# A change to a kernel

A Trainium2 kernel in raw Bass. Each change is traced through the code before it is run; then its result is given, and at the end why.

## The inputs

From the reference program:

~~~python
kernel_name = 'mk_conv_seq_d2_conv_nchw256_r2_c8f706'
~~~

The reference program's inputs, by name, type and shape:

~~~text
x: float32 [4, 128, 32, 32]
L0_conv_tm1_w: float32 [4, 128, 3, 3]
L0_conv_tm1_b: float32 [4]
L0_conv_tr1_w: float32 [2, 128, 3, 3]
L0_conv_tr1_b: float32 [2]
L0_conv_dcn1_w: float32 [128, 128, 3, 3]
L0_conv_bn1_g: float32 [128]
L0_conv_bn1_b: float32 [128]
L0_conv_tm2_w: float32 [4, 128, 3, 3]
L0_conv_tm2_b: float32 [4]
L0_conv_tr2_w: float32 [2, 128, 3, 3]
L0_conv_tr2_b: float32 [2]
L0_conv_dcn2_w: float32 [128, 128, 3, 3]
L0_conv_bn2_g: float32 [128]
L0_conv_bn2_b: float32 [128]
L1_conv_wq: float32 [16, 128]
L1_conv_bq: float32 [16]
L1_conv_wk: float32 [16, 128]
L1_conv_bk: float32 [16]
L1_conv_wv: float32 [128, 128]
L1_conv_bv: float32 [128]
L1_conv_gamma: float32 []
~~~

## The kernel

This version passes the check below. Parts that the changes do not touch are left out, as marked.

~~~python
import concourse.bass as bass
from concourse import mybir
from contextlib import ExitStack
def deform_resblock_attention(nc, x, tm_w, tm_b, tr_w, tr_b, dcn_w, bn_g, bn_b,
                              wq, bq, wk, bk, wv, bv, gamma, out, tables):
    f32, i32, bf16 = mybir.dt.float32, mybir.dt.int32, mybir.dt.bfloat16
    ALU, ACT, AX = mybir.AluOpType, mybir.ActivationFunctionType, mybir.AxisListType
    N, C, H, W = x.shape
    HW = H * W
    PIX = N * HW
    P = 128
    assert N * W == P and C == P
    KH = 3
    TAPS = KH * KH
    NOFF = 6
    BANK = 512
    TS = HW // P
    TROWS = P // W
    GTILES = BANK // P
    IGROUPS = TS // GTILES
    GROUPS = N * IGROUPS
    GT = TAPS * GTILES
    ITILES = IGROUPS * GT
    TILES = GROUPS * GT
    DENSE_FROM = TAPS // 2
    DENSE = [2] * GROUPS
    MOST = max(DENSE)
    GATHER = [[k for k in range(TAPS) if not DENSE_FROM <= k < DENSE_FROM + d] for d in DENSE]
    STEPS = [len(taps) for taps in GATHER]
    FIRST = [sum(STEPS[:g]) for g in range(GROUPS + 1)]
    BLOCKS = [(g, s) for g in range(GROUPS) for s in range(STEPS[g])]
    NB = len(BLOCKS)
    TAP0 = [sum(DENSE[:g]) for g in range(GROUPS + 1)]
    NT = TAP0[GROUPS]
    QT = TS
    CORNERS = [(0, 0), (0, 1), (1, 0), (1, 1)]
    UNITS = 4
    V_RING = 4
    ST_RING = 6
    SEL_RING = 3
    PARTS = 3
    HK = PARTS * W
    ROUND = 12582912.0
    REACH = P - W
    BN_EPS = 1e-5
    D = wq.shape[0]
    LAYERS = 2
    BV = LAYERS * NOFF
    GAM = BV + C
    ROWLEN = GAM + 1
    Q_PARTS = "hhmmhl"
    K_PARTS = "hmhmlh"
    STACK = len(Q_PARTS) * D
    KROWS = STACK + 3
    with ExitStack() as ctx:
        def sb(name, shape, dt=f32):
            return ctx.enter_context(nc.sbuf_tensor(name, shape, dt))
        def sem(name):
            return ctx.enter_context(nc.semaphore(name))
        X = sb("X", [P, PIX])
        A = [sb(f"A{l}", [P, PIX]) for l in range(LAYERS)]
        XN = [X, A[1]]
        XT = sb("XT", [P, PIX // P, C])
        ZS = sb("ZS", [P, KH, TS, KH * NOFF])
        US = sb("US", [P, TS, KH, NOFF])
        OFT = sb("OFT", [P, N, TS, NOFF])
# ... lines 67 to 78 left out
        pos = sb("pos", [P, 2, TILES])
# ... lines 80 to 85 left out
        G = sb("G", [P, UNITS, GTILES, 4 * C])
        grid_wi = sb("grid_wi", [P, W], i32)
        grid_w = sb("grid_w", [P, W])
        HP = sb("HP", [P, 2, MOST * GTILES, 2, PARTS, W], bf16)
        HS = sb("HS", [HK, 2, MOST, 2, BANK], bf16)
        SEL = sb("SEL", [P, QT + 1, P], bf16)
        ST = sb("ST", [P, ST_RING, BANK])
        CTD = sb("CTD", [P, BANK])
        V = sb("V", [P, V_RING, GTILES, C])
        U = sb("U", [P, V_RING, GTILES, C])
        CT = sb("CT", [P, 2, BANK])
# ... lines 97 to 128 left out
        HX = stack_tail[:, 0:2 * BANK].rearrange("p (r k) -> p r k", r=2)
        HATS = MOST * GTILES * 2 * W
        hatf, hatr = [stack_tail[:, 2 * BANK + j * HATS:2 * BANK + (j + 1) * HATS]
                      .rearrange("p (t a w) -> p t a w", a=2, w=W) for j in range(2)]
        F = A[1]
        probs = A[0][:].rearrange("p (r k) -> p r k", r=4)
        PRING = 4
# ... lines 136 to 140 left out
        OUT = gflat[:, 6 * HW:7 * HW].rearrange("p (b k) -> p b k", b=2)
        seli = gflat[:, 0:(QT + 1) * P].bitcast(i32).rearrange("p (q j) -> p q j", j=P)
        bank = [ctx.enter_context(nc.psum_tensor(f"bank{i}", [P, BANK], f32))[:] for i in range(2)]
        pair = [ctx.enter_context(nc.psum_tensor(f"pair{i}", [P, 2 * BANK], f32)) for i in range(3)]
# ... lines 145 to 174 left out
        off_pe = sem("off_pe")
        off_ready = sem("off_ready")
        dve_step = sem("dve_step")
        rows_ready = sem("rows_ready")
        wgt_ready = sem("wgt_ready")
        table_out = [[sem(f"table_out{l}_{n}") for n in range(N)] for l in range(LAYERS)]
# ... lines 181 to 200 left out
        resid_ready = sem("resid_ready")
        stack_ready = sem("stack_ready")
        keymax_full = sem("keymax_full")
        keymax_free = sem("keymax_free")
        score_full = sem("score_full")
        max_split = sem("max_split")
        stack_full = sem("stack_full")
        expd = sem("expd")
        weighed = sem("weighed")
        einv_ready = sem("einv_ready")
        y_ready = sem("y_ready")
        y_act = sem("y_act")
        out_ready = sem("out_ready")
        out_dma = [sem(f"out_dma{i}") for i in range(2)]
        sel_ready = sem("sel_ready")
        hats_full = [sem(f"hats_full{l}") for l in range(LAYERS)]
        hats_rest = [sem(f"hats_rest{l}") for l in range(LAYERS)]
        hats_high = [sem(f"hats_high{l}") for l in range(LAYERS)]
        hats_mid = [sem(f"hats_mid{l}") for l in range(LAYERS)]
        hats_ready = [sem(f"hats_ready{l}") for l in range(LAYERS)]
        hats_turned = [sem(f"hats_turned{l}") for l in range(LAYERS)]
        hs_ready = [sem(f"hs_ready{l}") for l in range(LAYERS)]
        hx_mm = [sem(f"hx_mm{l}") for l in range(LAYERS)]
        hx_ready = [sem(f"hx_ready{l}") for l in range(LAYERS)]
        hy_mm = [sem(f"hy_mm{l}") for l in range(LAYERS)]
        st_ready = [sem(f"st_ready{l}") for l in range(LAYERS)]
        dense_mm = [sem(f"dense_mm{l}") for l in range(LAYERS)]
        dense_cp = [sem(f"dense_cp{l}") for l in range(LAYERS)]
        dense_conv = [sem(f"dense_conv{l}") for l in range(LAYERS)]
        CONSTS = 1 + KH + 7
        SMALL = 2 * LAYERS + 9
        TABLE_AT = [0] + [(n - 1) * HW for n in range(1, N)]
        FILLS = 2 * 2
        MASKS = sum(p != "h" for p in Q_PARTS + K_PARTS) + (Q_PARTS + K_PARTS).count("l")
        def tile_cols(l, n, t):
            return XN[l][:, n * HW + t * P:n * HW + (t + 1) * P]
        AHEAD = 2
        TURN_AT = {n: 2 + 2 * (n - AHEAD) for n in range(AHEAD, N)}
        SUMS_AT = {n: TURN_AT[N - 1] + 2 + 3 * (n - AHEAD) for n in range(AHEAD, N)}
        TURN_FIRST = {at: n for n, at in TURN_AT.items()}
        TURN_SECOND = {at + 1: n for n, at in TURN_AT.items()}
        PRODUCTS = {at: n for n, at in SUMS_AT.items()}
        SUM_X = {at + 1: n for n, at in SUMS_AT.items()}
        SUM_Y = {at + 2: n for n, at in SUMS_AT.items()}
        RELU = {at - 2: n for n, at in TURN_AT.items()}
        POSITIONS = max(SUM_Y) + 1
        WEIGHTS = {6: 1, POSITIONS + 1: 2, POSITIONS + 3: 3}
        LATE_SETUP = {POSITIONS + 1 + i: 4 + i for i in range(4)}
        SETUPS = 8
        assert POSITIONS < FIRST[3] and max(WEIGHTS) + 3 < FIRST[4]
        ROWS = [[2, 3, 3, 3, 3, 2] if g == 0 else [2, 2, 2, 2, 3, 3, 2] for g in range(GROUPS)]
        USED = {}
        for g in range(GROUPS):
            assert sum(ROWS[g]) == QT * DENSE[g]
            for at, count in enumerate(ROWS[g]):
                done = sum(ROWS[g][:at])
                USED[FIRST[g] - (g > 0) + at] = [(g, y) for y in range(done, done + count)]
        TAP_DONE = {i: (g, y // QT) for i, rows in USED.items() for g, y in rows if y % QT == QT - 1}
        def hat_op(i):
            g, s = BLOCKS[i]
            if g + 1 == GROUPS:
                return None
            return ({2: ("turn", 0), 3: ("spread", 0), 4: ("turn", 1), 6: ("spread", 1)} if g == 0 else
                    {0: ("turn", 0), 2: ("spread", 0), 4: ("turn", 1), 6: ("spread", 1)}).get(s)
        def hats_step(i):
            if i < 2:
                return 1, {0: "split", 1: "last"}[i]
            g, s = BLOCKS[i]
            if g + 2 >= GROUPS:
                return None, None
            return g + 2, {2: "first", 4: "split", 6: "last"}.get(s)
        def casts_step(i):
            if i < 2:
                return 1, {0: "top", 1: "middle"}[i]
            g, s = BLOCKS[i]
            if g + 2 >= GROUPS:
                return None, None
            return g + 2, {3: "top", 5: "middle"}.get(s)
        def turn_acc(n, half):
            return xt_acc[half] if n < AHEAD else job_acc
        def z_acc(n):
            return (hat_acc if n < AHEAD else job_acc)[:, 0:TS * TAPS * NOFF]
        def setup_acc(i):
            return pair[0][:, BANK:2 * BANK] if i < 4 else job_acc
        def block_tile(i):
            g, s = BLOCKS[i]
            return g * GT + GATHER[g][s] * GTILES
        def gathers(l, i):
            return 16 * (l * len(range(i % UNITS, NB, UNITS)) + i // UNITS + 1)
        SLOTS = range(-1, N)
        SLOT_MAX = {0: (0, 1), 1: (2, 3), 2: (4,), 3: (5,), 4: (6,), 5: (7,)}
        FIRST_MAX = {0: (0, 1), 1: (2, 3), 2: (4, 5), 3: (6, 7)}
        SECOND_MAX = {0: (0,), 1: (1, 2), 2: (3,), 3: (4, 5), 4: (6,), 5: (7,)}
        FIRST_MISC = {i: (job,) for i, job in enumerate((("q", 0), ("q", 1), ("k", 0), ("k", 1)))}
        SLOT_MISC = {0: (("q", 0), ("q", 1)), 1: (("k", 0),), 2: (("k", 1),), 3: (("y", 0),),
                     4: (("y", 1),), 5: (("v", 0),), 6: (("v", 1),)}
        MAX_BY_SLOT = {-1: FIRST_MAX, 0: SECOND_MAX}
        def slot_max(s, step):
            return MAX_BY_SLOT.get(s, SLOT_MAX).get(step, ())
        def split_step(s):
            return max(MAX_BY_SLOT.get(s, SLOT_MAX))
        def next_scores(s):
            return split_step(s) + 2 if s < 0 else TS - 1
        def misc_jobs(s, step):
            for what, half in (FIRST_MISC if s < 0 else SLOT_MISC).get(step, ()):
                n = s + {"q": 2, "k": 2, "v": 1, "y": -1}[what]
                if 0 <= n < N and (what != "v" or s >= 0):
                    yield what, n, half
        FIRST_JOBS = [(what, 0, half) for what in "qkv" for half in range(2)]
        LAST_JOBS = [("y", N - 1, half) for half in range(2)]
        JOBS = FIRST_JOBS + [j for s in SLOTS for step in range(TS) for j in misc_jobs(s, step)] + LAST_JOBS
        JOB = {job: i for i, job in enumerate(JOBS)}
        OWN_BANK = {}
        for half in range(2):
            OWN_BANK["q", 0, half] = pair[1][:, half * BANK:(half + 1) * BANK]
            OWN_BANK["k", 0, half] = pair[0][:, half * BANK:(half + 1) * BANK]
            OWN_BANK["v", 0, half] = out_acc[half][:]
        for what in "qk":
            OWN_BANK[what, 1, 0] = out_acc[2][:]
        OWN_BANK["y", N - 1, 1] = pair[1][:, 0:BANK]
        def job_bank(job):
            return OWN_BANK[job] if job in OWN_BANK else misc[:]
        def misc_uses(job):
            uses = JOB[job] - len(FIRST_JOBS)
            return uses - 1 if uses < 4 or job == LAST_JOBS[1] else uses
        YD = 2 * 3
        def out_tile(t):
            return out_acc[t // 3][:, (t % 3) * (C + 1):(t % 3 + 1) * (C + 1)]
        def keymax_pair(n, t):
            return pair[t % 2 if n == 0 else 0]
        block = ctx.enter_context(nc.Block())
        @block.sync
        def _(sp):
            def load_image(n):
                sp.dma_start(X[:, n * HW:(n + 1) * HW], x[n].rearrange("c h w -> c (h w)")).then_inc(x_in[n], 16)
            def load_dcn(m):
                sp.dma_start(dcn_nat[m][:], dcn_w[m].rearrange("o c i j -> o (c i j)")).then_inc(dcnw_in[m], 16)
            def write_table(l, n):
                sp.wait_ge(xt_dve, l * N + n + 1)
                sp.wait_ge(xt_act, l * N + n + 1)
                for s, (dy, dx) in enumerate(CORNERS):
                    first = TABLE_AT[n] + W + 1 - (dy * W + dx)
                    sp.dma_start(tables[min(n, 1)][first:first + HW, s * C:(s + 1) * C].rearrange("(t p) c -> p t c", p=P),
                                 XT[:, n * TS:(n + 1) * TS, :]).then_inc(table_out[l][n], 16)
# ... lines 345 to 366 left out
            for j, b in enumerate((bq, bk)):
                sp.dma_start(cols_row[:, j, :].rearrange("a (b d) -> a b d", d=D),
                             b.rearrange("(a u d) -> a u d", a=1, u=1)
                             .broadcast_to([1, len(Q_PARTS), D])).then_inc(small_in, 16)
            for j, w in enumerate((wq, wk, wv)):
                sp.dma_start(qkv_nat[0:w.shape[0], j, :], w).then_inc(small_in, 16)
# ... lines 373 to 385 left out
        def _(pool):
# ... lines 387 to 405 left out
            for l in range(LAYERS):
                pool.wait_ge(fill_out, 16 * FILLS)
                for i, (g, s) in enumerate(BLOCKS):
                    n = g // IGROUPS
                    if s == 0 and g % IGROUPS == 0:
                        pool.wait_ge(rows_ready, 3 * l + min(n, AHEAD) + 1)
                        for m in range(n, N if n else 1):
                            pool.wait_ge(table_out[l][m], 16 * 4)
# ... lines 414 to 429 left out
        def _(act):
# ... lines 431 to 436 left out
            for l in range(LAYERS):
                def relu_input(n):
                    if l:
                        own = slice(n * HW, (n + 1) * HW)
                        act.activation(XN[1][:, own], A[0][:, own], ACT.Relu, bias=bn_shift,
                                       scale=bn_scale).then_inc(xn_ready, 1)
                def z_copy(n):
                    act.wait_ge(z_pe, l * N + n + 1)
                    act.copy(ZS[:].rearrange("p x t j -> p t x j"),
                             z_acc(n).rearrange("p (t x j) -> p t x j", t=TS, x=KH)).then_inc(z_act, 1)
                def u_copy(n):
                    act.wait_ge(u_pe, l * N + n + 1)
                    act.copy(US[:].rearrange("p t y j -> p (t y j)"), u_acc).then_inc(u_act, 1)
                def xt_copy(n):
                    act.wait_ge(xt_pe, 2 * (l * N + n) + 2)
                    if l:
                        act.wait_ge(table_out[0][n], 16 * 4)
                    act.copy(XT[:, n * TS + 4:(n + 1) * TS, :], turn_acc(n, 1)[:]).then_inc(xt_act, 1)
                def setup(i):
# ... lines 456 to 459 left out
                    elif i < 7:
                        m, third = divmod(i - 1, 3)
                        k0, k1 = (0, 4, 8, 9)[third:third + 2]
                        act.copy(dcn_T[m][:, k0:k1, :].rearrange("p k o -> p (k o)"), setup_acc(i)[:, 0:(k1 - k0) * P])
                    else:
                        act.copy(off_T[1][:], setup_acc(i)[:, 0:TAPS * NOFF])
                        act.copy(rowb[:, NOFF:ROWLEN], setup_acc(i)[:, 128:128 + ROWLEN - NOFF])
                        act.copy(wv_T[:], setup_acc(i)[:, 384:512])
                        act.copy(cols[:], setup_acc(i)[0:STACK, 60:66])
                        for j in range(2):
                            at = 320 + j * 32
                            act.copy(qk_T[:, j, :].rearrange("p (b d) -> p b d", d=D),
                                     setup_acc(i)[:, at:at + D].unsqueeze(1).broadcast_to([P, len(Q_PARTS), D]))
                    act.drain().then_inc(setup_cp, 1)
                if l:
                    act.wait_ge(norm_ready, 1)
                    act.wait_ge(acc_cp[0], GROUPS)
                relu_input(0)
                if l == 0:
# ... lines 479 to 482 left out
                    for i in range(1, 4):
                        setup(i)
                else:
                    xt_copy(0)
                    z_copy(0)
                    u_copy(0)
                for n in range(1, AHEAD):
                    relu_input(n)
                    xt_copy(n)
                    z_copy(n)
                    u_copy(n)
                def scale(i, rows):
                    if rows[0] == 0 and i >= V_RING:
                        act.wait_ge(turned[l], i - V_RING + 1)
                    for r in rows:
                        tile = block_tile(i) + r
                        act.wait_ge(gathered[i % UNITS][r], gathers(l, i))
                        act.activation(V[:, i % V_RING, r, :], G[:, i % UNITS, r, 0:C], ACT.Copy,
                                       scale=wgt[:, tile:tile + 1, 0])
                        act.activation(U[:, i % V_RING, r, :], G[:, i % UNITS, r, 3 * C:4 * C], ACT.Copy,
                                       scale=wgt[:, tile:tile + 1, 3]).then_inc(scaled[l], 1)
                def hats_top(g):
                    act.wait_ge(hats_full[l], g + 1)
                    if g >= 2:
                        act.wait_ge(hats_turned[l], TAP0[g - 1])
                    tiles = DENSE[g] * GTILES
                    act.copy(HP[:, g % 2, 0:tiles, :, 0, :].rearrange("p t a w -> p (t a) w"),
                             hatf[:, 0:tiles].rearrange("p t a w -> p (t a) w")).then_inc(hats_high[l], 1)
                def hats_middle(g):
                    act.wait_ge(hats_rest[l], g + 1)
                    tiles = DENSE[g] * GTILES
                    act.copy(HP[:, g % 2, 0:tiles, :, 1, :].rearrange("p t a w -> p (t a) w"),
                             hatr[:, 0:tiles].rearrange("p t a w -> p (t a) w")).then_inc(hats_mid[l], 1)
                def hats_copy(g, j):
                    act.wait_ge(hats_turned[l], TAP0[g] + j + 1)
                    act.copy(HS[:, g % 2, j, :, :].rearrange("q a p -> q (a p)"),
                             hat_acc.bitcast(bf16)[0:HK, :]).then_inc(hs_ready[l], 1)
                def column_copy(g, j):
                    d = TAP0[g] + j
                    act.wait_ge(hx_mm[l], d + 1)
                    if d >= 2:
                        act.wait_ge(st_ready[l], QT * (d - 1))
                    act.copy(HX[:, d % 2, :], hat_acc).then_inc(hx_ready[l], 1)
                def dense_copy(g, j):
                    d = TAP0[g] + j
                    act.wait_ge(dense_mm[l], QT * (d + 1))
                    if d:
                        act.wait_ge(dense_conv[l], d)
                    act.copy(CTD[:], dense_acc).then_inc(dense_cp[l], 1)
                def group_copy(g):
                    act.wait_ge(conv_mm[l], FIRST[g + 1])
                    act.copy(A[l][:, g * BANK:(g + 1) * BANK], conv_acc).then_inc(acc_cp[l], 1)
                hats_top(0)
                hats_middle(0)
                hats_copy(0, 0)
                column_copy(0, 0)
                act.wait_ge(wgt_ready, l * N + 1)
                scale(0, range(GTILES))
                hats_copy(0, 1)
                column_copy(0, 1)
                scale(1, range(GTILES))
                scale(2, range(GTILES))
                for i, (g, s) in enumerate(BLOCKS):
                    act.wait_ge(turned[l], i + 1)
                    if i >= 2:
                        act.wait_ge(conv_mm[l], i - 1)
                    act.copy(CT[:, i % 2, :], turn_bank).then_inc(turned_cp[l], 1)
                    if i + 3 < NB:
                        if BLOCKS[i + 3][1] == 0 and BLOCKS[i + 3][0] % IGROUPS == 0:
                            act.wait_ge(wgt_ready, l * N + BLOCKS[i + 3][0] // IGROUPS + 1)
                        scale(i + 3, range(0, GTILES // 2))
                    if i and hat_op(i - 1):
                        what, j = hat_op(i - 1)
                        (hats_copy if what == "turn" else column_copy)(BLOCKS[i - 1][0] + 1, j)
                    if i + 3 < NB:
                        scale(i + 3, range(GTILES // 2, GTILES))
                    if i in TAP_DONE:
                        dense_copy(*TAP_DONE[i])
                    if s == 0 and g:
                        group_copy(g - 1)
                    made, what = casts_step(i)
                    if what == "top":
                        hats_top(made)
                    if what == "middle":
                        hats_middle(made)
                    if i in TURN_SECOND:
                        xt_copy(TURN_SECOND[i])
                    if i in PRODUCTS:
                        z_copy(PRODUCTS[i])
                    if i in SUM_X:
                        u_copy(SUM_X[i])
                    if i in RELU:
                        relu_input(RELU[i])
                    if l == 0 and i in LATE_SETUP:
                        setup(LATE_SETUP[i])
                group_copy(GROUPS - 1)
                act.wait_ge(var_ready, l + 1)
                act.sqrt(root, veps).then_inc(root_ready, 1)
            act.activation(warm[:], ones[:, 0:1], ACT.Exp)
            act.wait_ge(norm_ready, 2)
            def relu(n):
                for half in range(2):
                    own = slice(n * HW + half * BANK, n * HW + (half + 1) * BANK)
                    act.wait_ge(res_add, 2 * n + half + 1)
                    act.activation(F[:, own], F[:, own], ACT.Relu, bias=bn_shift).then_inc(f_ready, 1)
            def misc_copy(job):
                what, n, half = job
                if what in "qk":
                    j = "qk".index(what)
                    if n:
                        act.wait_ge(stack_ready, 2 * (n - 1) + j + 1)
                    act.wait_ge(misc_full, JOB[job] + 1)
                    act.activation(qk32[:, j, half * BANK:(half + 1) * BANK], job_bank(job)[0:STACK], ACT.Identity,
                                   bias=cols[:, j:j + 1]).then_inc(qk_cp, 1)
                    if n:
                        act.wait_ge(qk_cp, 4 * n + 2 * j + half + 1)
                        act.sem_inc(misc_free, 1)
            def high(n, j):
                act.wait_ge(qk_cp, 4 * n + 2 * j + 2)
                act.copy(parts[:, j, :], qk32[:, j, :]).then_inc(part_cast, 1)
            def middle(n, j):
                act.wait_ge(resid_ready, 2 * n + j + 1)
                act.copy(parts[:, j, :], resid[:, j, :]).then_inc(part_cast, 1)
            def normalise(n):
                act.wait_ge(einv_ready, 3 * (n + 1))
                if n:
                    act.wait_ge(misc_full, JOB["y", n - 1, 1] + 1)
                for t in range(YD, TS):
                    act.activation(yT[:, t, :], out_tile(t)[:, 0:C], ACT.Copy,
                                   scale=einv[:, n, t:t + 1]).then_inc(y_act, 1)
            def exps(n, j):
                i = n * TS + j
                act.wait_ge(score_full, i + 1)
                if i >= PRING:
                    act.wait_ge(weighed, i - PRING + 1)
                act.activation(probs[:, i % PRING, :], pair[1][:], ACT.Exp).then_inc(expd, 1)
            relu(0)
            for job in FIRST_JOBS:
                misc_copy(job)
                if job[0] in "qk" and job[2] == 1:
                    high(0, "qk".index(job[0]))
            middle(0, 0)
            middle(0, 1)
            relu(1)
            for s in SLOTS:
# ... lines 628 to 649 left out
        def _(dve):
            steps = [0]
            def step(instruction):
                steps[0] += 1
                instruction.then_inc(dve_step, 1)
                dve.wait_ge(dve_step, steps[0])
# ... lines 656 to 658 left out
            for j, held in enumerate((Q_PARTS, K_PARTS)):
                for b, part in enumerate(held):
                    at = slice(b * D, (b + 1) * D)
                    if part != "h":
                        dve.memset(cols_row[:, 2 + j, at], -1.0).then_inc(consts_dve, 1)
                    if part == "l":
                        dve.memset(cols_row[:, 4 + j, at], -1.0).then_inc(consts_dve, 1)
            dve.wait_ge(consts, CONSTS)
            step(dve.tensor_scalar(grid_i[:, 0:1], grid_i[:, 0:1], W - 1, None, ALU.bitwise_and))
# ... lines 668 to 674 left out
            def tile_range(n0, n1):
                return slice(n0 * ITILES, n1 * ITILES)
# ... lines 677 to 695 left out
            def sample_rows(n0, n1):
                tiles = tile_range(n0, n1)
                step(dve.tensor_scalar(low[:, :, tiles], pos[:, :, tiles], -0.5, 0.0, ALU.add, ALU.max))
                step(dve.tensor_scalar(low[:, :, tiles], low[:, :, tiles], float(H - 2), ROUND, ALU.min, ALU.add))
                step(dve.tensor_scalar(low[:, :, tiles], low[:, :, tiles], -ROUND, None, ALU.add))
                step(dve.scalar_tensor_tensor(rowf[:, tiles], low[:, 0, tiles], float(W), low[:, 1, tiles],
                                              ALU.mult, ALU.add))
                for n in range(n0, n1):
                    own = tile_range(n, n + 1)
                    last = dve.tensor_scalar(rowi[:, own], rowf[:, own], float(TABLE_AT[n] + W + 1), None, ALU.add)
                last.then_inc(rows_ready, 1)
            def bilinear_weights(n):
                tiles = tile_range(n, n + 1)
                step(dve.tensor_tensor(dist[:, 0], pos[:, :, tiles], low[:, :, tiles], ALU.subtract))
                step(dve.tensor_scalar(dist[:, 1], dist[:, 0], -1.0, None, ALU.add))
                for e in range(2):
                    last = dve.scalar_tensor_tensor(hat[:, e], dist[:, e], -1.0, dist[:, e], ALU.mult, ALU.max)
                step(last)
                for e in range(2):
                    last = dve.tensor_scalar(hat[:, e], hat[:, e], 1.0, -1.0, ALU.min, ALU.add)
                step(last)
                for s, (dy, dx) in enumerate(CORNERS):
                    last = dve.tensor_tensor(wgt[:, tiles, s], hat[:, dy, 0], hat[:, dx, 1], ALU.mult)
                last.then_inc(wgt_ready, 1)
            for l in range(LAYERS):
                def xt_copy(n):
                    dve.wait_ge(xt_pe, 2 * (l * N + n) + 1)
                    if l:
                        dve.wait_ge(table_out[0][n], 16 * 4)
                    dve.tensor_copy(XT[:, n * TS:n * TS + 4, :], turn_acc(n, 0)[:]).then_inc(xt_dve, 1)
                def add_bias(n):
                    dve.wait_ge(off_pe, l * N + n + 1)
                    dve.tensor_tensor(OFT[:, n, :, :], off_acc.rearrange("p (t j) -> p t j", j=NOFF),
                                      rowb[:, l * NOFF:(l + 1) * NOFF].unsqueeze(1).broadcast_to([P, TS, NOFF]),
                                      ALU.add).then_inc(off_ready, 1)
                xt_copy(0)
                if l == 0:
                    dve.tensor_scalar(SEL[:], seli[:], gridw[:], None, ALU.is_equal).then_inc(sel_ready, 1)
                dve.wait_ge(setup_cp, SETUPS if l else 1)
                add_bias(0)
                dve.wait_ge(off_ready, l * N + 1)
                positions(0, 1)
                sample_rows(0, 1)
                bilinear_weights(0)
                for n in range(1, AHEAD):
                    xt_copy(n)
                    add_bias(n)
                dve.wait_ge(off_ready, l * N + AHEAD)
                positions(1, AHEAD)
                sample_rows(1, AHEAD)
                dve.wait_ge(wgt_ready, l * N + 1)
                def corner_sums(i):
                    for r in range(GTILES):
                        tile = block_tile(i) + r
                        dve.wait_ge(gathered[i % UNITS][r], gathers(l, i))
                        dve.wait_ge(scaled[l], GTILES * i + r + 1)
                        for corner_no, to in ((1, V), (2, U)):
                            last = dve.scalar_tensor_tensor(
                                to[:, i % V_RING, r, :], G[:, i % UNITS, r, corner_no * C:(corner_no + 1) * C],
                                wgt[:, tile:tile + 1, corner_no], to[:, i % V_RING, r, :], ALU.mult, ALU.add)
                        last.then_inc(corner[l], 1)
                def hats_first(g):
                    tiles = DENSE[g] * GTILES
                    at = g * GT + DENSE_FROM * GTILES
                    hat2 = hatf[:, 0:tiles].rearrange("p t a w -> p (t a) w")
                    step(dve.tensor_tensor(
                        hatf[:, 0:tiles],
                        pos[:, :, at:at + tiles].rearrange("p a t -> p t a").unsqueeze(3)
                        .broadcast_to([P, tiles, 2, W]),
                        grid_w[:].unsqueeze(1).unsqueeze(1).broadcast_to([P, tiles, 2, W]), ALU.subtract))
                    step(dve.scalar_tensor_tensor(hat2, hat2, -1.0, hat2, ALU.mult, ALU.max))
                    dve.tensor_scalar(hat2, hat2, 1.0, -1.0, ALU.min, ALU.add).then_inc(hats_full[l], 1)
                def hats_split(g):
                    tiles = DENSE[g] * GTILES
                    dve.wait_ge(hats_full[l], g + 1)
                    dve.wait_ge(hats_high[l], g + 1)
                    dve.tensor_tensor(hatr[:, 0:tiles].rearrange("p t a w -> p (t a) w"),
                                      hatf[:, 0:tiles].rearrange("p t a w -> p (t a) w"),
                                      HP[:, g % 2, 0:tiles, :, 0, :].rearrange("p t a w -> p (t a) w"),
                                      ALU.subtract).then_inc(hats_rest[l], 1)
                def hats_last(g):
                    tiles = DENSE[g] * GTILES
                    dve.wait_ge(hats_rest[l], g + 1)
                    dve.wait_ge(hats_mid[l], g + 1)
                    dve.tensor_tensor(HP[:, g % 2, 0:tiles, :, 2, :].rearrange("p t a w -> p (t a) w"),
                                      hatr[:, 0:tiles].rearrange("p t a w -> p (t a) w"),
                                      HP[:, g % 2, 0:tiles, :, 1, :].rearrange("p t a w -> p (t a) w"),
                                      ALU.subtract).then_inc(hats_ready[l], 1)
                def product(g, y):
                    d, all_y = TAP0[g] + y // QT, QT * TAP0[g] + y
                    dve.wait_ge(hy_mm[l], all_y + 1)
                    if y % QT == 0:
                        dve.wait_ge(hx_ready[l], d + 1)
                    if all_y >= ST_RING:
                        dve.wait_ge(dense_mm[l], all_y - ST_RING + 1)
                    dve.tensor_tensor(ST[:, all_y % ST_RING, :], sel_acc[all_y % SEL_RING], HX[:, d % 2, :],
                                      ALU.mult).then_inc(st_ready[l], 1)
                def group_stats(g):
                    dve.wait_ge(acc_cp[l], g + 1)
                    dve.bn_stats(stats[:, g, :], A[l][:, g * BANK:(g + 1) * BANK]).then_inc(acc_stats[l], 1)
                hats_first(0)
                hats_split(0)
                hats_last(0)
                corner_sums(0)
                for now in USED[0]:
                    product(*now)
                corner_sums(1)
                hats_first(1)
                for i, (g, s) in enumerate(BLOCKS):
                    more = i + 2 < NB
                    for now in USED.get(i + 1, ()):
                        product(*now)
                    if more:
                        if BLOCKS[i + 2][1] == 0 and BLOCKS[i + 2][0] % IGROUPS == 0:
                            dve.wait_ge(wgt_ready, l * N + BLOCKS[i + 2][0] // IGROUPS + 1)
                        corner_sums(i + 2)
                    if s == 1 and g:
                        group_stats(g - 1)
                    made, what = hats_step(i)
                    if what == "first":
                        hats_first(made)
                    if what == "split":
                        hats_split(made)
                    if what == "last":
                        hats_last(made)
                    if i in TURN_FIRST:
                        xt_copy(TURN_FIRST[i])
                    if i in SUM_Y:
                        add_bias(SUM_Y[i])
                    if i == POSITIONS:
                        dve.wait_ge(off_ready, (l + 1) * N)
                        positions(AHEAD, N)
                        sample_rows(AHEAD, N)
                    if i in WEIGHTS:
                        bilinear_weights(WEIGHTS[i])
                group_stats(GROUPS - 1)
                dve.wait_ge(acc_stats[l], GROUPS)
                step(dve.bn_aggr(mv[:], stats[:].rearrange("p g s -> p (g s)")))
                dve.tensor_scalar(veps, mv[:, 1:2], BN_EPS, None, ALU.add).then_inc(var_ready, 1)
                dve.wait_ge(small_in, 16 * SMALL)
                dve.wait_ge(root_ready, l + 1)
                dve.wait_ge(var_ready, l + 1)
                step(dve.reciprocal(rinv, root))
                step(dve.tensor_tensor(sq, rinv, rinv, ALU.mult))
                step(dve.tensor_tensor(corr, sq, veps, ALU.mult))
                step(dve.tensor_scalar(corr, corr, -0.5, 1.5, ALU.mult, ALU.add))
                step(dve.tensor_tensor(rinv, rinv, corr, ALU.mult))
                step(dve.tensor_tensor(bn_scale, rinv, bn[l][:, 0:1], ALU.mult))
                step(dve.tensor_tensor(mscale, mv[:, 0:1], bn_scale, ALU.mult))
                dve.tensor_tensor(bn_shift, bn[l][:, 1:2], mscale, ALU.subtract).then_inc(norm_ready, 1)
            dve.wait_ge(norm_ready, LAYERS)
            dve.wait_ge(acc_cp[1], GROUPS)
            def add_residual(n):
                for half in range(2):
                    own = slice(n * HW + half * BANK, n * HW + (half + 1) * BANK)
                    dve.scalar_tensor_tensor(F[:, own], F[:, own], bn_scale, X[:, own], ALU.mult,
                                             ALU.add).then_inc(res_add, 1)
            def take_high(n, j):
                dve.wait_ge(part_cast, 4 * n + j + 1)
                dve.scalar_tensor_tensor(resid[:, j, :], parts[:, j, :], cols[:, 2 + j:3 + j], qk32[:, j, :],
                                         ALU.mult, ALU.add).then_inc(resid_ready, 1)
            def take_middle(n, j):
                dve.wait_ge(part_cast, 4 * n + 2 + j + 1)
                dve.scalar_tensor_tensor(stacks[0:STACK, n, j, :], parts[:, j, :], cols[:, 4 + j:5 + j],
                                         resid[:, j, :], ALU.mult, ALU.add).then_inc(stack_ready, 1)
            def key_max(n, t):
                dve.wait_ge(keymax_full, n * (TS + 1) + t + 1)
                dve.tensor_reduce(nmax[:, n, t:t + 1], keymax_pair(n, t)[:], axis=AX.X, op=ALU.max,
                                  negate=True).then_inc(keymax_free, 1)
            def split_max(n):
                dve.wait_ge(keymax_free, n * TS + TS)
                b = n % 2
                step(dve.tensor_copy(nmax_p[:, b, 0, :], nmax[:, n, :]))
                step(dve.tensor_tensor(nmax_r[:, b, :], nmax[:, n, :], nmax_p[:, b, 0, :], ALU.subtract))
                step(dve.tensor_copy(nmax_p[:, b, 1, :], nmax_r[:, b, :]))
                dve.tensor_tensor(nmax_p[:, b, 2, :], nmax_r[:, b, :], nmax_p[:, b, 1, :],
                                  ALU.subtract).then_inc(max_split, 1)
            def normalise(n):
                dve.wait_ge(weighed, (n + 1) * TS)
                if n:
                    dve.wait_ge(misc_full, JOB["y", n - 1, 1] + 1)
                for t in range(0, TS, 3):
                    tiles = min(3, TS - t)
                    sums = out_acc[t // 3][:, 0:tiles * (C + 1)].rearrange("p (t c) -> p t c", c=C + 1)[:, :, C]
                    dve.reciprocal(einv[:, n, t:t + tiles], sums).then_inc(einv_ready, 1)
                dve.wait_ge(einv_ready, 3 * (n + 1))
                for t in range(YD):
                    dve.tensor_scalar(yT[:, t, :], out_tile(t)[:, 0:C], einv[:, n, t:t + 1], None,
                                      ALU.mult).then_inc(y_ready, 1)
            def misc_copy(job):
                what, n, half = job
                if what == "v":
                    dve.wait_ge(misc_full, JOB[job] + 1)
                    dve.tensor_tensor(vT[:, n, 4 * half:4 * half + 4, 0:C],
                                      job_bank(job).rearrange("p (t c) -> p t c", c=C),
                                      rowb[:, BV:BV + C].unsqueeze(1).broadcast_to([P, 4, C]),
                                      ALU.add).then_inc(misc_free if n else first_v, 1)
                if what == "y":
                    dve.wait_ge(misc_full, JOB[job] + 1)
                    if n:
                        dve.wait_ge(out_dma[half], 16 * n)
                    dve.scalar_tensor_tensor(OUT[:, half, :], job_bank(job), rowb[:, GAM:GAM + 1],
                                             F[:, n * HW + half * BANK:n * HW + (half + 1) * BANK],
                                             ALU.mult, ALU.add).then_inc(out_ready, 1)
                    dve.wait_ge(out_ready, 2 * n + half + 1)
                    dve.sem_inc(misc_free, 1)
# ... lines 902 to 933 left out
        def _(pe):
            def transposes(bank_cols, tiles):
                for j, tile in enumerate(tiles):
                    last = pe.transpose(bank_cols[:, j * P:(j + 1) * P], tile, ident)
                return last
            def warm_up(count, to=bank[0]):
                for _ in range(count):
                    pe.matmul(to, zeros[:, 0:P], zeros[:], start=True, stop=True)
# ... lines 942 to 944 left out
            for l in range(LAYERS):
                def turn_input(n, half):
                    if n >= AHEAD:
                        if half:
                            pe.wait_ge(xt_dve, l * N + n + 1)
                        elif n > AHEAD:
                            pe.wait_ge(xt_act, l * N + n)
                    elif l * N + n:
                        pe.wait_ge((xt_dve, xt_act)[half], l * N + n)
                    if l and n == 0:
                        pe.wait_ge(st_ready[0], QT * NT)
                    transposes(turn_acc(n, half), [tile_cols(l, n, 4 * half + j) for j in range(4)]).then_inc(xt_pe, 1)
                def image_in(n):
                    if l == 0:
                        pe.wait_ge(x_in[n], 16)
                    else:
                        pe.wait_ge(xn_ready, n + 1)
                def products(n, half):
                    if half == 0:
# ... lines 964 to 968 left out
                        elif n > AHEAD:
                            pe.wait_ge(off_ready, l * N + n)
                        elif l and n == 0:
                            pe.wait_ge(hx_ready[0], NT)
# ... lines 973 to 977 left out
                def sum_x(n):
                    pe.wait_ge(z_act, l * N + n + 1)
                    if l * N + n:
                        pe.wait_ge(off_ready, l * N + n)
                    for j in range(KH):
                        last = pe.matmul(u_acc, band[:, j, REACH:REACH + P], ZS[:, j, :, :].rearrange("p t j -> p (t j)"),
                                         start=(j == 0), stop=(j == KH - 1))
                    last.then_inc(u_pe, 1)
                def sum_y(n):
                    pe.wait_ge(u_act, l * N + n + 1)
                    moves = [(0, 0, 0), (-1, -W, 0), (1, W, 0), (-1, P - W, -1), (1, W - P, 1)]
                    for j, (dy, by, other) in enumerate(moves):
                        t0, t1 = max(0, -other), TS - max(0, other)
                        last = pe.matmul(off_acc.rearrange("p (t j) -> p t j", j=NOFF)[:, t0:t1, :],
                                         band[:, 1, REACH + by:REACH + by + P], US[:, t0 + other:t1 + other, dy + 1, :],
                                         start=(j == 0), stop=(j == len(moves) - 1))
                    last.then_inc(off_pe, 1)
                def setup(i):
                    if i:
                        pe.wait_ge(setup_cp, i)
                    if i == 4:
                        pe.wait_ge(off_ready, N)
                    if i in (0, SETUPS - 1):
                        m = min(i, 1)
# ... lines 1002 to 1055 left out
                def turn(i):
                    pe.wait_ge(corner[l], GTILES * (i + 1))
                    if i:
                        pe.wait_ge(turned_cp[l], i)
                    for r in range(GTILES):
                        to = turn_bank[:, r * P:(r + 1) * P]
                        pe.matmul(to, V[:, i % V_RING, r, :], ident, start=True, stop=False, is_transpose=True)
                        last = pe.matmul(to, U[:, i % V_RING, r, :], ident, start=False, stop=True, is_transpose=True)
                    last.then_inc(turned[l], 1)
                def turn_hats(g, j):
# ... lines 1066 to 1069 left out
                    else:
                        pe.wait_ge(z_act, l * N + AHEAD)
                    to = hat_acc.bitcast(bf16)[0:HK, :].rearrange("q (a t p) -> q a t p", a=2, t=GTILES)
                    for a in range(2):
# ... lines 1074 to 1078 left out
                def spread_columns(g, j):
                    pe.wait_ge(hs_ready[l], TAP0[g] + j + 1)
                    pe.matmul(hat_acc, SEL[0:HK, QT, :], HS[:, g % 2, j, 1, :], start=True, stop=True) \
                        .then_inc(hx_mm[l], 1)
                def spread_rows(g, y):
                    j, t = divmod(y, QT)
                    all_y = QT * TAP0[g] + y
                    pe.wait_ge(hs_ready[l], TAP0[g] + j + 1)
                    if all_y >= SEL_RING:
                        pe.wait_ge(st_ready[l], all_y - SEL_RING + 1)
                    pe.matmul(sel_acc[all_y % SEL_RING], SEL[0:HK, t, :], HS[:, g % 2, j, 0, :], start=True,
                              stop=True).then_inc(hy_mm[l], 1)
                def use_dense(g, y):
                    j, t = divmod(y, QT)
                    all_y = QT * TAP0[g] + y
                    n = g // IGROUPS
                    if t == 0 and TAP0[g] + j:
                        pe.wait_ge(dense_cp[l], TAP0[g] + j)
                    if y == 0 and g % IGROUPS == 0 and n >= AHEAD:
                        pe.wait_ge(xt_act, l * N + n + 1)
                        pe.wait_ge(xt_dve, l * N + n + 1)
                    pe.wait_ge(st_ready[l], all_y + 1)
                    pe.matmul(dense_acc, XT[:, g // IGROUPS * TS + t, :], ST[:, all_y % ST_RING, :], start=(t == 0),
                              stop=(t == QT - 1)).then_inc(dense_mm[l], 1)
                def conv_dense(g, j):
                    pe.wait_ge(dense_cp[l], TAP0[g] + j + 1)
                    pe.matmul(conv_acc, dcn_T[l][:, DENSE_FROM + j, :], CTD[:], start=False, stop=False) \
                        .then_inc(dense_conv[l], 1)
                def conv(i):
                    g, s = BLOCKS[i]
                    if s == 0 and g:
                        pe.wait_ge(acc_cp[l], g)
                    pe.wait_ge(turned_cp[l], i + 1)
                    pe.matmul(conv_acc, dcn_T[l][:, GATHER[g][s], :], CT[:, i % 2, :], start=(s == 0),
                              stop=(s == STEPS[g] - 1)).then_inc(conv_mm[l], 1)
# ... lines 1114 to 1118 left out
                if l == 0:
                    pe.wait_ge(setup_cp, 4)
                pe.wait_ge(xt_dve, l * N + AHEAD)
                pe.wait_ge(xt_act, l * N + AHEAD)
                for now in USED[0]:
                    spread_rows(*now)
# ... lines 1125 to 1159 left out
            pe.wait_ge(turned_cp[1], NB)
            pe.wait_ge(acc_cp[1], GROUPS)
            pe.wait_ge(identb_ready, 1)
            def misc_job(job):
# ... lines 1164 to 1175 left out
                else:
                    pe.wait_ge(y_ready, n * YD + min(4 * half + 4, YD))
                    if half:
                        pe.wait_ge(y_act, (n + 1) * (TS - YD))
# ... lines 1180 to 1196 left out
            def max_rows(n):
                pe.wait_ge(max_split, n + 1)
                for t in range(TS):
                    last = pe.matmul(pair[0][STACK:KROWS, t * P:(t + 1) * P], nmax_p[:, n % 2, :, t], identb[:],
                                     start=True, stop=True)
                last.then_inc(keymax_full, 1)
            def scores(n, j):
                i = n * TS + j
                if j == 0:
                    pe.wait_ge(stack_full, n + 1)
                    pe.wait_ge(ones_ready, 2)
                if i:
                    pe.wait_ge(expd, i)
                for half in range(2):
                    last = pe.matmul(pair[1][:, half * BANK:(half + 1) * BANK],
                                     stacks[0:KROWS, n, 0, j * P:(j + 1) * P],
                                     stacks[0:KROWS, n, 1, half * BANK:(half + 1) * BANK], start=True, stop=True)
                last.then_inc(score_full, 1)
# ... lines 1215 to 1257 left out
_LAYER = ['tm{}_w', 'tm{}_b', 'tr{}_w', 'tr{}_b', 'dcn{}_w', 'bn{}_g', 'bn{}_b']
_ATTN = ['wq', 'bq', 'wk', 'bk', 'wv', 'bv', 'gamma']
def kernel(**inputs):
# ... lines 1261 to 1266 left out
    def dram(name):
        a = _np.ascontiguousarray(inputs[name])
        if a.ndim == 0:
            a = a.reshape(1)
        arrays[f"in_{name}_dram"] = a
        return nc.dram_tensor(f"in_{name}_dram", a.shape, _mybir.dt.from_np(a.dtype), kind="ExternalInput").ap()
# ... lines 1273 to 1276 left out
    out = nc.dram_tensor("out_0_dram", (n, c, h, w), _mybir.dt.float32, kind="ExternalOutput").ap()
    tables = [nc.dram_tensor(f"table{i}", [images * h * w + w + 1, 4 * c], _mybir.dt.float32)
# ... lines 1279 to 1283 left out
~~~

## The check

Each version is built for the chip and then run in the instruction-level simulator with its race detector on. The run must end, and the outputs must be finite and agree with the reference within bounds. A version can fail by a data race, a semaphore race, a deadlock, NaN or inf, wrong values, a read of memory that it has not written, or a refusal by the build. The simulator fills memory that was never written with NaN and refuses most reads of bytes that still belong to an earlier tile.

## Change 1, to the kernel above

~~~diff
--- before.py
+++ after.py
@@ -213,6 +213,7 @@
         out_ready = sem("out_ready")
         out_dma = [sem(f"out_dma{i}") for i in range(2)]
         sel_ready = sem("sel_ready")
+        hats_ramp = [sem(f"hats_ramp{l}") for l in range(LAYERS)]
         hats_full = [sem(f"hats_full{l}") for l in range(LAYERS)]
         hats_rest = [sem(f"hats_rest{l}") for l in range(LAYERS)]
         hats_high = [sem(f"hats_high{l}") for l in range(LAYERS)]
@@ -268,14 +269,14 @@
             g, s = BLOCKS[i]
             if g + 2 >= GROUPS:
                 return None, None
-            return g + 2, {2: "first", 4: "split", 6: "last"}.get(s)
+            return g + 2, {4: "split", 6: "last"}.get(s)
         def casts_step(i):
             if i < 2:
                 return 1, {0: "top", 1: "middle"}[i]
             g, s = BLOCKS[i]
             if g + 2 >= GROUPS:
                 return None, None
-            return g + 2, {3: "top", 5: "middle"}.get(s)
+            return g + 2, {1: "ramp 0", 2: "ramp 1", 3: "top", 5: "middle"}.get(s)
         def turn_acc(n, half):
             return xt_acc[half] if n < AHEAD else job_acc
         def z_acc(n):
@@ -501,7 +502,25 @@
                                        scale=wgt[:, tile:tile + 1, 0])
                         act.activation(U[:, i % V_RING, r, :], G[:, i % UNITS, r, 3 * C:4 * C], ACT.Copy,
                                        scale=wgt[:, tile:tile + 1, 3]).then_inc(scaled[l], 1)
+                def hats_ramps(g, j):
+                    if g == 0 and j == 0:
+                        act.wait_ge(off_ready, l * N + 1)
+                        act.wait_ge(rows_ready, 3 * l + 1)
+                    if j == 0:
+                        act.wait_ge(hats_rest[l], g)
+                        if g % IGROUPS == 0 and g:
+                            act.wait_ge(rows_ready, 3 * l + min(g // IGROUPS, AHEAD) + 1)
+                    for t in range(j * GTILES, (j + 1) * GTILES):
+                        at = g * GT + DENSE_FROM * GTILES + t
+                        for a in range(2):
+                            last = act.activation(hatf[:, t, a, :], grid_w[:], ACT.Abs, bias=pos[:, a, at:at + 1],
+                                                  scale=-1.0)
+                    last.then_inc(hats_ramp[l], 1)
                 def hats_top(g):
+                    tiles = DENSE[g] * GTILES
+                    act.wait_ge(hats_ramp[l], 2 * (g + 1))
+                    act.activation(hatf[:, 0:tiles], hatf[:, 0:tiles], ACT.Relu, bias=1.0,
+                                   scale=-1.0).then_inc(hats_full[l], 1)
                     act.wait_ge(hats_full[l], g + 1)
                     if g >= 2:
                         act.wait_ge(hats_turned[l], TAP0[g - 1])
@@ -532,6 +551,8 @@
                 def group_copy(g):
                     act.wait_ge(conv_mm[l], FIRST[g + 1])
                     act.copy(A[l][:, g * BANK:(g + 1) * BANK], conv_acc).then_inc(acc_cp[l], 1)
+                for j in range(DENSE[0]):
+                    hats_ramps(0, j)
                 hats_top(0)
                 hats_middle(0)
                 hats_copy(0, 0)
@@ -541,6 +562,8 @@
                 hats_copy(0, 1)
                 column_copy(0, 1)
                 scale(1, range(GTILES))
+                for j in range(DENSE[1]):
+                    hats_ramps(1, j)
                 scale(2, range(GTILES))
                 for i, (g, s) in enumerate(BLOCKS):
                     act.wait_ge(turned[l], i + 1)
@@ -561,6 +584,8 @@
                     if s == 0 and g:
                         group_copy(g - 1)
                     made, what = casts_step(i)
+                    if what in ("ramp 0", "ramp 1"):
+                        hats_ramps(made, int(what[-1]))
                     if what == "top":
                         hats_top(made)
                     if what == "middle":
@@ -754,17 +779,6 @@
                                 to[:, i % V_RING, r, :], G[:, i % UNITS, r, corner_no * C:(corner_no + 1) * C],
                                 wgt[:, tile:tile + 1, corner_no], to[:, i % V_RING, r, :], ALU.mult, ALU.add)
                         last.then_inc(corner[l], 1)
-                def hats_first(g):
-                    tiles = DENSE[g] * GTILES
-                    at = g * GT + DENSE_FROM * GTILES
-                    hat2 = hatf[:, 0:tiles].rearrange("p t a w -> p (t a) w")
-                    step(dve.tensor_tensor(
-                        hatf[:, 0:tiles],
-                        pos[:, :, at:at + tiles].rearrange("p a t -> p t a").unsqueeze(3)
-                        .broadcast_to([P, tiles, 2, W]),
-                        grid_w[:].unsqueeze(1).unsqueeze(1).broadcast_to([P, tiles, 2, W]), ALU.subtract))
-                    step(dve.scalar_tensor_tensor(hat2, hat2, -1.0, hat2, ALU.mult, ALU.max))
-                    dve.tensor_scalar(hat2, hat2, 1.0, -1.0, ALU.min, ALU.add).then_inc(hats_full[l], 1)
                 def hats_split(g):
                     tiles = DENSE[g] * GTILES
                     dve.wait_ge(hats_full[l], g + 1)
@@ -793,14 +807,12 @@
                 def group_stats(g):
                     dve.wait_ge(acc_cp[l], g + 1)
                     dve.bn_stats(stats[:, g, :], A[l][:, g * BANK:(g + 1) * BANK]).then_inc(acc_stats[l], 1)
-                hats_first(0)
                 hats_split(0)
                 hats_last(0)
                 corner_sums(0)
                 for now in USED[0]:
                     product(*now)
                 corner_sums(1)
-                hats_first(1)
                 for i, (g, s) in enumerate(BLOCKS):
                     more = i + 2 < NB
                     for now in USED.get(i + 1, ()):
@@ -812,8 +824,6 @@
                     if s == 1 and g:
                         group_stats(g - 1)
                     made, what = hats_step(i)
-                    if what == "first":
-                        hats_first(made)
                     if what == "split":
                         hats_split(made)
                     if what == "last":
~~~

### Trace

**Step 1. The hunks in order.**
- `hats_ramp[l]`: one new semaphore per layer.
- `hats_step`: the entry `2: "first"` is dropped, leaving 4 "split" and 6 "last".
- `casts_step`: the table gains `1: "ramp 0", 2: "ramp 1"` beside 3 "top" and 5 "middle".
- New ACT function `hats_ramps(g, j)`: waits on `off_ready`, `rows_ready`, `hats_rest[l]`; reads `grid_w` and `pos`; writes four tiles of `hatf`; one increment of `hats_ramp[l]`.
- `hats_top(g)`: first waits for `hats_ramp[l]` at 2(g+1), then an in-place Relu on `hatf` that increments `hats_full[l]`.
- ACT prologue: `hats_ramps(0, 0..1)` before `hats_top(0)`, and `hats_ramps(1, 0..1)` between `scale(1, ...)` and `scale(2, ...)`.
- ACT loop: a dispatch for "ramp 0" and "ramp 1".
- DVE: `hats_first`, its two prologue calls and its loop dispatch are removed.

**Step 2. Sizes.** Outputs use halves of BANK = 512, and the `SLOT_MAX` tables fit TS = 8. So HW = 1024, W = 32, N = 4, IGROUPS = 2, GROUPS = 8. `DENSE` is 2 everywhere, and 9 taps less 2 gives STEPS = 7 and NB = 56. GT = 36. Blocks 0 to 6 are (0,0) to (0,6).

**Step 3. Is the arithmetic the same?** Before: min(|pos - w|, 1) - 1, which is minus the hat. Now: Abs(-w + pos), then Relu(1 - that), which is plus the hat. `product` multiplies a row hat spread through `sel_acc` by a column hat in `HX`, so both signs flip and the product keeps its sign. The three-part bf16 split is indifferent to sign. Values close, rounding apart.

**Step 4. Are the operands legal?** `pos[:, a, at:at+1]` is a [P, 1] fp32 bias; the Trainium skill (ScalarE: Activation LUTs) allows scale and bias as immediates or per-partition pointers, and lists abs and relu among the cheap functions present in every set. `hatf[:, t, a, :]` and `grid_w[:]` are both [P, 32]. All are in SBUF. How the builder carries `bias=1.0` is not printed; the ISA form is legal.

**Step 5. Is `pos` ready when ACT reads it?** `sample_rows` on DVE reads `pos` after `positions` and ends in `rows_ready`, three increments per layer. Group 0 waits for 3l+1, group 2 for 3l+2, groups 4 and 6 for 3l+3. Those values match the images 0, 1 and 2..3 that each call covers. The body of `positions` is left out, as is the write of `grid_w`. Layer 1 overwriting `pos` is held back because DVE's `hats_split(7)` waits for `hats_full[0]` at 8, which follows all ramps of layer 0.

**Step 6. Is the old `hatf` finished before a ramp overwrites it?** `hats_ramps(g, 0)` waits `hats_rest[l]` at g, so the split of group g-1 has read `hatf`. The ACT copy in `hats_top(g-1)` precedes that split through `hats_high`. Between layers, `hats_last(7)` waits for `hats_rest[0]` at 8 before DVE reaches the next `rows_ready`. This holds.

**Step 7. Prologue counts of `hats_ramp[l]`.** `hats_ramps(0,0)` and `(0,1)` give 2; `hats_top(0)` wants 2(0+1) = 2 and passes. It raises `hats_full[l]` to 1 and `hats_high[l]` to 1. DVE's `hats_split(0)` then raises `hats_rest[l]` to 1. `hats_ramps(1,0)` wants `hats_rest[l]` at 1 and passes. With `(1,1)` the count of `hats_ramp[l]` is 4.

**Step 8. Does every later group get both ramps?** Trips of the ACT loop through `casts_step`:
- i = 0: `if i < 2: return 1, {0: "top", 1: "middle"}[i]` gives (1, "top"). `hats_top(1)` wants 4 and has 4.
- i = 1: the same early return gives (1, "middle"). The block is (0, 1), whose table entry would be "ramp 0" for group 2, but the table is never reached.
- i = 2: block (0, 2) gives (2, "ramp 1"). `hats_ramps(2, 1)` skips the `j == 0` waits, writes tiles 4 to 7, and raises `hats_ramp[l]` to 5.
- i = 3: block (0, 3) gives (2, "top"). `hats_top(2)` runs `act.wait_ge(hats_ramp[l], 2 * (g + 1))`, a wait for 6.

**Step 9. Can anything else supply the sixth increment?** The only increment is `last.then_inc(hats_ramp[l], 1)` inside `hats_ramps`, which only ACT issues. The next call would be `hats_ramps(3, 0)` at block (1, 1), i = 8, behind the wait at i = 3 in ACT's own queue. `hats_ramp` is a name new in this diff, so the left-out code of the unchanged kernel cannot touch it. The wait stands at 5 against 6 for ever.

**Step 10. Does another failure come before it?** `hats_ramps(2, 1)` at i = 2 writes `hatf` without its own wait on `hats_rest[l]`. DVE's `hats_split(1)` reads `hatf` at its trip 0. At i = 1 ACT's `hats_middle(1)` has already waited for `hats_rest[l]` at g + 1 = 2, so that read is complete. `pos` for image 1 is then guarded by no ramp wait of its own. DVE issues `sample_rows(1, AHEAD)` and waits on its steps before `hats_split(0)`, whose `hats_rest` ACT has seen, so the read is ordered as well. Tiles 0 to 3 of `hatf` would be stale for group 2, but no one consumes them, since ACT stops before the Relu.

**Step 11. A middle and a last trip, for completeness.** For g = 2, i = 15 and 16 would deliver both ramps of group 4, and `rows_ready` 3l+3 comes from DVE trip POSITIONS = 12, so no cycle arises there. The last made group is 7, from g = 5. Only group 2 loses a ramp.

**Step 12. Weighing.** Values, operands and printed orderings hold up. The early return for i < 2 swallows "ramp 0" of group 2. In layer 0, ACT is expected to stop at block 3 on `hats_ramp[0]` at 5 of 6. DVE then starves at `hats_split(2)` on `hats_full[0]`. This is certain on every schedule, so a deadlock is the forecast.

Verdict before the run: it deadlocks (chance of passing: 2 in 100).

### Result

The version deadlocked.

~~~text
DeadlockException: Deadlock detected!
simulate(): machine quiescent with 22 timeline(s) still parked — deadlock:
  Core 0: ACT waits for an instruction of its own.
  Core 0: ACT is stuck at I-2583 (Activation, kernel.py:522): hats_ramp0 (Sem194) is 5 and must be >= 6. ACT I-2700 (Activation, kernel.py:516) would add 1, but comes 79 instructions after this wait, on the same engine; 9 more instructions would add to it.
  Core 0
~~~

## Trying a fix

Step 8 found this: `hats_ramp0` at 5 of 6 (ACT, I-2583) is the wait of `hats_top(2)`, short by `hats_ramps(2, 0)`. A repair must issue that call before trip 3; after `hats_middle(1)` on trip 1, the table's intended place, its waits are already met.

~~~diff
--- before.py
+++ after.py
@@ -591,4 +591,6 @@
                     if what == "middle":
                         hats_middle(made)
+                    if i == 1:
+                        hats_ramps(2, 0)
                     if i in TURN_SECOND:
                         xt_copy(TURN_SECOND[i])
~~~

Group 2 now gets both ramps, so `hats_ramp[l]` reaches 6 before `hats_top(2)` in each layer. `hats_rest[l]` at 2 has been seen by `hats_middle(1)`, and `rows_ready` at 3l+2 comes from the DVE prologue, so no cycle is added. Later groups take both ramps from the table. What remains is what the deadlock hid: later orderings of `hatf` and `pos`, and left-out users of `stack_tail`. The printed waits cover these. Chance of passing: 87 in 100.

The patched version passed the check.

The pass confirms that group 2 now gets both ramps in both layers; it was not run on a chip. The patch cures the fault and gives up no part of the change, only tidiness: trip 1 is hard-coded outside `casts_step`. Issuing `hats_ramps(2, 0)` on trip 2, ahead of "ramp 1", would also serve. "The printed waits cover these" claims too much: for left-out users of `stack_tail` it was a guess. "Before trip 3" was too strict: the call has only to come ahead of `hats_top(2)`, which trip 3 itself issues late.

## Why change 1 failed

A wait cannot be met by an increment queued behind it on its own engine; the rule comes from the code and the message. Before the change the early return hid nothing: the tables for later groups began at s = 2 in `hats_step` and s = 3 in `casts_step`, and one `hats_first` call wrote all of a group's `hatf`. A chip would hang as well (not run), since the code issues no sixth increment ahead of the wait.

The trace in hindsight. The forecast was right, by the real cause. Steps 8 and 9 decided it, and both hold. The result settles the doubt of step 9 whether another source could supply the missing increment: the ten left in layer 0 are all later. The pass of the patched version settles the arithmetic of step 3 and the immediate `bias=1.0` of step 4, in the simulator only. Step 5 leaned on the left-out body of `positions` and write of `grid_w`; the pass showed no fault there. The starving of DVE in step 12 is likely; the message counts 22 parked timelines and names only ACT.

To carry over. When work is moved into an existing schedule function, run its early returns for the first trips and count, for each group, the increments that can come before its wait: those of other engines that do not depend on it, and on its own engine only those queued ahead of it.
